# Start-up rework of the blur and binary conv kernel: filter staging and padding, x/band/weight load placement across queues, semaphore split, and output store shares

A Trainium2 kernel in raw Bass, reviewed for correctness before it was run.

## The reference

~~~python
import numpy as np
import jax
import jax.numpy as jnp
def _softmax(x, axis=-1):
    return jax.nn.softmax(x, axis=axis)
def _gelu(x):
    return jax.nn.gelu(x, approximate=True)
def _silu(x):
    return jax.nn.silu(x)
def _sigmoid(x):
    return jax.nn.sigmoid(x)
def _layernorm(x, axis=-1, eps=1e-05):
    m = jnp.mean(x, axis=axis, keepdims=True)
    v = jnp.var(x, axis=axis, keepdims=True)
    return (x - m) / jnp.sqrt(v + eps)
def _scatter_add(tgt, idx, src, axis=0):
    return tgt.at[idx].add(src)
def _segment_sum(src, seg, n):
    return jax.ops.segment_sum(src, seg, n)
kernel_name = 'mk_conv_seq_d2_conv_nchw64_r4_80fe60'
def setup_inputs(seed: int=0):
    np.random.seed(seed)
    _w = jnp.asarray
    def _rec_inputs():
        import jax
        import jax.numpy as jnp
        _gk = jax.random.key(seed)
        x = 1.508e-05 + 1 * jax.random.normal(jax.random.fold_in(_gk, 1), (16, 16, 64, 64), jnp.float32)
        return x
    x = _rec_inputs()
    def _L0_conv_setup():
        import jax, jax.numpy as jnp
        import numpy as np
        from jax import lax
        D = 2
        SIGMA = 2.0
        K = 9
        CH = 16
        PAD = (K - 1) // 2
        STRIDE = 1
        def make_gaussian_filter(sigma, k, channels):
            mean = (k - 1) / 2.0
            c = jnp.arange(k, dtype=jnp.float32) - mean
            g1 = jnp.exp(-c ** 2 / (2.0 * sigma ** 2))
            f = g1[:, None] * g1[None, :]
            f = f / jnp.sum(f)
            return jnp.broadcast_to(f[None, None], (channels, 1, k, k))
        def _blur(x, filt, groups):
            return lax.conv_general_dilated(x, filt, window_strides=(STRIDE, STRIDE), padding=[(PAD, PAD), (PAD, PAD)], dimension_numbers=('NCHW', 'OIHW', 'NCHW'), feature_group_count=groups)
        key = jax.random.key(seed)
        x = jax.random.normal(key, (16, CH, 64, 64), dtype=jnp.float32)
        filt = make_gaussian_filter(SIGMA, K, CH)
        return {'x': x, 'filt': filt}
    _L0_conv_all = _L0_conv_setup()
    _L0_conv_in = {k: v for k, v in _L0_conv_all.items() if k in ('filt',)}
    del _L0_conv_all
    def _L1_conv_setup():
        import jax, jax.numpy as jnp
        import numpy as np
        OUT_CHN, IN_CHN, K = (16, 16, 3)
        STRIDE, PADDING = (1, 1)
        def binary_activation(x):
            out_forward = jnp.sign(x)
            m1 = (x < -1).astype(jnp.float32)
            m2 = (x < 0).astype(jnp.float32)
            m3 = (x < 1).astype(jnp.float32)
            out1 = -1.0 * m1 + (x * x + 2.0 * x) * (1.0 - m1)
            out2 = out1 * m2 + (-x * x + 2.0 * x) * (1.0 - m2)
            out3 = out2 * m3 + 1.0 * (1.0 - m3)
            return jax.lax.stop_gradient(out_forward) - jax.lax.stop_gradient(out3) + out3
        def binarize_weights(weights):
            w = weights.reshape(OUT_CHN, IN_CHN, K, K)
            scale = jnp.mean(jnp.abs(w), axis=(1, 2, 3), keepdims=True)
            scale = jax.lax.stop_gradient(scale)
            bw_no_grad = scale * jnp.sign(w)
            clipped = jnp.clip(w, -1.0, 1.0)
            return jax.lax.stop_gradient(bw_no_grad) - jax.lax.stop_gradient(clipped) + clipped
        key = jax.random.key(seed)
        kx, kw = jax.random.split(key)
        x = jax.random.normal(kx, (16, 16, 56, 56), dtype=jnp.float32)
        weights = jax.random.uniform(kw, (OUT_CHN * IN_CHN * K * K, 1), dtype=jnp.float32) * 0.001
        return {'x': x, 'weights': weights}
    _L1_conv_all = _L1_conv_setup()
    _L1_conv_in = {k: v for k, v in _L1_conv_all.items() if k in ('weights',)}
    del _L1_conv_all
    return {'x': x, 'L0_conv_filt': _L0_conv_in['filt'], 'L1_conv_weights': _L1_conv_in['weights']}
def reference(x, L0_conv_filt, L1_conv_weights):
    import jax
    import jax.numpy as jnp
    def _L0_conv_ref(x, filt):
        import jax, jax.numpy as jnp
        import numpy as np
        from jax import lax
        D = 2
        SIGMA = 2.0
        K = 9
        CH = 16
        PAD = (K - 1) // 2
        STRIDE = 1
        def make_gaussian_filter(sigma, k, channels):
            mean = (k - 1) / 2.0
            c = jnp.arange(k, dtype=jnp.float32) - mean
            g1 = jnp.exp(-c ** 2 / (2.0 * sigma ** 2))
            f = g1[:, None] * g1[None, :]
            f = f / jnp.sum(f)
            return jnp.broadcast_to(f[None, None], (channels, 1, k, k))
        def _blur(x, filt, groups):
            return lax.conv_general_dilated(x, filt, window_strides=(STRIDE, STRIDE), padding=[(PAD, PAD), (PAD, PAD)], dimension_numbers=('NCHW', 'OIHW', 'NCHW'), feature_group_count=groups)
        y = _blur(x, filt, CH)
        ones = jnp.ones((1, 1) + x.shape[2:], dtype=x.dtype)
        w = _blur(ones, filt[:1], 1)
        return y / w
    def _L1_conv_ref(x, weights):
        import jax, jax.numpy as jnp
        import numpy as np
        OUT_CHN, IN_CHN, K = (16, 16, 3)
        STRIDE, PADDING = (1, 1)
        def binary_activation(x):
            out_forward = jnp.sign(x)
            m1 = (x < -1).astype(jnp.float32)
            m2 = (x < 0).astype(jnp.float32)
            m3 = (x < 1).astype(jnp.float32)
            out1 = -1.0 * m1 + (x * x + 2.0 * x) * (1.0 - m1)
            out2 = out1 * m2 + (-x * x + 2.0 * x) * (1.0 - m2)
            out3 = out2 * m3 + 1.0 * (1.0 - m3)
            return jax.lax.stop_gradient(out_forward) - jax.lax.stop_gradient(out3) + out3
        def binarize_weights(weights):
            w = weights.reshape(OUT_CHN, IN_CHN, K, K)
            scale = jnp.mean(jnp.abs(w), axis=(1, 2, 3), keepdims=True)
            scale = jax.lax.stop_gradient(scale)
            bw_no_grad = scale * jnp.sign(w)
            clipped = jnp.clip(w, -1.0, 1.0)
            return jax.lax.stop_gradient(bw_no_grad) - jax.lax.stop_gradient(clipped) + clipped
        bw = binarize_weights(weights)
        xa = binary_activation(x)
        y = jax.lax.conv_general_dilated(xa, bw, window_strides=(STRIDE, STRIDE), padding=[(PADDING, PADDING), (PADDING, PADDING)], dimension_numbers=('NCHW', 'OIHW', 'NCHW'))
        return y
    def _gn(v, G=32, eps=1e-05):
        B_, C_, H_, W_ = v.shape
        g = v.reshape(B_, G, C_ // G, H_, W_)
        m = jnp.mean(g, axis=(2, 3, 4), keepdims=True)
        s = jnp.var(g, axis=(2, 3, 4), keepdims=True)
        return ((g - m) / jnp.sqrt(s + eps)).reshape(v.shape)
    def _ln_c(v, eps=1e-06):
        m = jnp.mean(v, axis=1, keepdims=True)
        s = jnp.var(v, axis=1, keepdims=True)
        return (v - m) / jnp.sqrt(s + eps)
    def _ln_t(v, eps=1e-05):
        m = jnp.mean(v, axis=-1, keepdims=True)
        s = jnp.var(v, axis=-1, keepdims=True)
        return (v - m) / jnp.sqrt(s + eps)
    def _to_tokens(v):
        B_, C_, H_, W_ = v.shape
        return v.reshape(B_, C_, H_ * W_).transpose(0, 2, 1)
    def _from_tokens(t, like):
        B_, C_, H_, W_ = like.shape
        return t.transpose(0, 2, 1).reshape(B_, C_, H_, W_)
    x = _L0_conv_ref(x, L0_conv_filt)
    x = _L1_conv_ref(x, L1_conv_weights)
    return x
_drawn_inputs = setup_inputs
def setup_inputs(seed=0):
    import zlib
    import numpy as np
    out = dict(_drawn_inputs(seed))
    spreads = {}
    factors = {}
    for name, (base, spread) in spreads.items():
        noise = np.random.default_rng([zlib.crc32(name.encode()), seed]).standard_normal(out[name].shape)
        drawn = base * np.exp(spread * noise) if base else spread * noise
        out[name] = jnp.asarray(drawn.astype(out[name].dtype))
    for name, factor in factors.items():
        out[name] = (out[name] * factor).astype(out[name].dtype)
    return out
~~~

## The kernel before

This version passed the check below.

~~~python
import concourse.bass as bass
from concourse import mybir
from contextlib import ExitStack
def blur_binary_conv(nc, x, filt, weights, out):
    f32, i32, f8 = mybir.dt.float32, mybir.dt.int32, mybir.dt.float8e4
    ALU, ACT, AX = mybir.AluOpType, mybir.ActivationFunctionType, mybir.AxisListType
    B, C, H, W = x.shape
    K1 = filt.shape[2]
    K2 = 3
    CO = out.shape[1]
    PAD1 = K1 // 2
    S = 8
    NT = H // S
    NI = NT + 1
    SR, RQ = 2, 4
    GROUPS = C // 4
    PAIRS = C // 2
    HALVES = 2
    TH = NT // HALVES
    N = TH * NT * B
    STEPS = HALVES * GROUPS
    ROWS1 = 2 * S + S - 1
    ROW0 = S - 1
    PITCH = ROWS1 * S * 2
    TABLE = S * PITCH
    SLOTS = S + 2
    RUN = N // 4
    SLOT = 2 * S * RUN
    PAIR = SLOTS * SLOT
    WRAP = (TH - 1) * NT * B // 4
    R2, Q2 = 4, 2
    WINDOWS = 4
    GB = 4
    KINDS = 3
    MAIN, FROM_ABOVE, FROM_BELOW = range(KINDS)
    WLEN = KINDS * WINDOWS * 128
    RING, Y_RING = 4, 3
    KL = 4
    WARM_UP = 34
    COQ = 4
    table = nc.dram_tensor("filter_table", (C * TABLE,), f32)
    sign_words = nc.dram_tensor("sign_words", (HALVES * PAIRS * PAIR,), f32)
    weight_words = nc.dram_tensor("weight_words", (C * R2 * Q2 * WLEN // 4,), f32)
    ctx = ExitStack()
    with ctx:
        def sb(name, shape, dt):
            return ctx.enter_context(nc.sbuf_tensor(name, shape, dt))
        def sem(name):
            return ctx.enter_context(nc.semaphore(name))
        filt_pad = sb("filt_pad", [C, K1, 3 * S], f32)
        table_sb = sb("table_sb", [C, S, K1, S, 2], f32)
        w_in = sb("w_in", [C, CO, K2, K2], f32)
        w_out = sb("w_out", [128, C * K2 * K2], f32)
        w_abs = sb("w_abs", [128, C * K2 * K2], f32)
        w_sum = sb("w_sum", [128, 1], f32)
        scale = sb("scale", [128, 1], f32)
        w_rows = sb("w_rows", [C, R2, Q2, KINDS, WINDOWS, 128], f8)
        w_band = sb("w_band", [128, KINDS, WINDOWS, 128], f8)
        zeros = sb("zeros", [HALVES * PAIRS, 2 * S * NT * B // 4], f32)
        x_raw = sb("x_raw", [128, GROUPS, NI, RQ, W], f32)
        x_edge = sb("x_edge", [128, GROUPS, 2, NI, RQ, S], f32)
        x_t = sb("x_t", [128, GROUPS, NI, NI, 32], f32)
        bands = sb("bands", [128, 2 * GROUPS, 2, 64, 2], f32)
        idle_sign = sb("idle_sign", [C, 1], f32)
        idle = sb("idle", [128, N], mybir.dt.bfloat16)
        ones_raw = sb("ones_raw", [128, 2, RQ, S], f32)
        ones_cols = sb("ones_cols", [128, 2, 32], f32)
        ones_t = sb("ones_t", [128, NI, NI], f32)
        flip_cols = sb("flip_cols", [128, NT * NT], i32)
        flip = sb("flip", [128, HALVES, TH * NT, B // 4], i32)
        sg = sb("sg", [128, HALVES, PAIRS, N], f8)
        taps = sb("taps", [128, HALVES, GB, 4, N], f8)
        y_cols = sb("y_cols", [128, Y_RING, N], f32)
        y_sb = sb("y_sb", [128, HALVES, CO // COQ, 2, S, W], f32)
        ps_a = [[ctx.enter_context(nc.psum_tensor(f"ps_a{a}{i}", [128, N], f32)) for i in range(2)]
                for a in range(2)]
        ps_b = [ctx.enter_context(nc.psum_tensor(f"ps_b{i}", [128, N], f32)) for i in range(RING)]
        filt_pad_zeroed, filt_loaded, w_loaded = sem("filt_pad_zeroed"), sem("filt_loaded"), sem("w_loaded")
        table_zeroed, table_filled, table_stored = sem("table_zeroed"), sem("table_filled"), sem("table_stored")
        pads_zeroed, edges_zeroed, edges_ready = sem("pads_zeroed"), sem("edges_zeroed"), sem("edges_ready")
        x_pool_loaded = sem("x_pool_loaded")
        x_loaded = [sem(f"x_loaded{G}") for G in range(GROUPS)]
        bands_loaded = [sem(f"bands_loaded{G}") for G in range(GROUPS)]
        tiles_ready = sem("tiles_ready")
        ones_set, ones_cut, ones_turned, ones_filled, ones_ready = (
            sem("ones_set"), sem("ones_cut"), sem("ones_turned"), sem("ones_filled"), sem("ones_ready"))
        idle_zeroed, sign_table_loaded = sem("idle_zeroed"), sem("sign_table_loaded")
        norm_done, flip_cols_ready, flip_ready = sem("norm_done"), sem("flip_cols_ready"), sem("flip_ready")
        abs_ready, sum_ready, scale_ready = sem("abs_ready"), sem("sum_ready"), sem("scale_ready")
        w_rows_zeroed, w_signs_placed, w_rows_ready = (
            sem("w_rows_zeroed"), sem("w_signs_placed"), sem("w_rows_ready"))
        w_rows_stored, w_band_loaded = sem("w_rows_stored"), sem("w_band_loaded")
        zeros_ready, slots_zeroed = sem("zeros_ready"), sem("slots_zeroed")
        sums_done, signs_taken, signs_ready = sem("sums_done"), sem("signs_taken"), sem("signs_ready")
        signs_stored = [sem(f"signs_stored{s}") for s in range(STEPS)]
        wraps_stored = [sem(f"wraps_stored{s}") for s in range(STEPS)]
        taps_loaded = [sem(f"taps_loaded{h}") for h in range(HALVES)]
        y_summed, y_scaled, y_turned = sem("y_summed"), sem("y_scaled"), sem("y_turned")
        sp_stored, act_stored, pool_stored = sem("sp_stored"), sem("act_stored"), sem("pool_stored")
        block = ctx.enter_context(nc.Block())
        def group(h, g):
            return [(h, g, j) for j in range(2)]
        SEAM = group(0, 0) + group(0, 1) + group(0, 2)
        LATE = group(0, 3) + [b for g in range(GB) for b in group(1, g)]
        BANKS = SEAM + LATE
        ORDER = [(0, 0), (1, 0), (0, 1), (0, 2), (1, 1), (0, 3), (1, 2), (1, 3)]
        def step(h, G):
            return ORDER.index((h, G))
        def stored(s):
            return (16 * 4, 16 * 4) if s < STEPS - 1 else (16 * 6, 16 * 2)
        def load_x(eng, G, a, sr, u, done=None):
            p = 64 * a + 32 * sr
            first = 1 if sr == 0 else 0
            eng.dma_start(x_raw[p + u:p + 32:2, G, first:first + NT].rearrange("i t r w -> i t (r w)"),
                          bass.AP(x.tensor, ((4 * G + 2 * a + u) * H + RQ * (1 - sr)) * W,
                                  [[C * H * W, B], [S * W, NT], [1, RQ * W]])
                          ).then_inc(x_loaded[G] if done is None else done, 16)
        def filter_columns(odd, d):
            return (table_sb[:, :, :, KL * odd:KL * odd + KL, d],
                    bass.AP(filt_pad, S - 1 + S * d - 2 * (KL - 1) - odd,
                            [[K1 * 3 * S, C], [1, S], [3 * S, K1], [2, KL]]))
        def load_bands(eng, G, halves=range(2)):
            eng.wait_ge(table_zeroed, 16)
            eng.wait_ge(table_stored, 16)
            for u in range(2):
                for a in halves:
                    eng.dma_start(bands[64 * a:64 * a + 64, 2 * G + u].rearrange("k r m d -> k (r m d)"),
                                  bass.AP(table, (4 * G + 2 * a + u) * TABLE,
                                          [[2 * S, S], [PITCH, S], [1, 256]])).then_inc(bands_loaded[G], 16)
        X_PARTS = [(a, sr, u) for a in range(2) for sr in range(2) for u in range(2)]
        FIRST = 5
        def wait_x(eng, G):
            if G == 0:
                eng.wait_ge(x_pool_loaded, 16 * (8 - FIRST))
            eng.wait_ge(x_loaded[G], 16 * (8 if G else FIRST))
        def store_signs(eng, h, G, a):
            for u in range(2):
                eng.dma_start(bass.AP(sign_words, (h * PAIRS + 2 * G + a) * PAIR + SLOT + u * S * RUN,
                                      [[SLOT, S], [RUN, S], [1, RUN]]),
                              sg[64 * u:64 * u + 64, h, 2 * G + a].bitcast(f32)
                              ).then_inc(signs_stored[step(h, G)], 16)
        def store_wrap_above(eng, h, G, done):
            for u in range(2):
                eng.dma_start(bass.AP(sign_words, (h * PAIRS + 2 * G) * PAIR + 9 * SLOT + u * S * RUN + RUN - WRAP,
                                      [[RUN, S], [PAIR, 2], [1, WRAP]]),
                              sg[64 * u:64 * u + S, h, 2 * G:2 * G + 2, 0:4 * WRAP].bitcast(f32)
                              ).then_inc(done[step(h, G)], 16)
        def store_wrap_below(eng, h, G):
            for u in range(2):
                eng.dma_start(bass.AP(sign_words, (h * PAIRS + 2 * G) * PAIR + u * S * RUN,
                                      [[RUN, S], [PAIR, 2], [1, WRAP]]),
                              sg[64 * u + 64 - S:64 * u + 64, h, 2 * G:2 * G + 2, N - 4 * WRAP:N].bitcast(f32)
                              ).then_inc(wraps_stored[step(h, G)], 16)
        def load_taps(eng, h, G):
            eng.wait_ge(signs_stored[step(h, G)], stored(step(h, G))[0])
            eng.wait_ge(wraps_stored[step(h, G)], stored(step(h, G))[1])
            for a in range(2):
                p = 16 * (2 * G + a)
                eng.dma_start(taps[p:p + 16, h].rearrange("k g j n -> k g (j n)").bitcast(f32),
                              bass.AP(sign_words, (h * PAIRS + 2 * G + a) * PAIR,
                                      [[4 * RUN, 16], [2 * SLOT, GB], [1, 4 * RUN]])
                              ).then_inc(taps_loaded[h], 16)
        STAGES = [(h, gp) for h in range(HALVES) for gp in range(2)]
        QUARTERS = [(q, tb) for q in range(COQ) for tb in range(2)]
        def store_stage(eng, h, gp, share, done):
            last = max(BANKS.index(b) for b in group(h, 2 * gp) + group(h, 2 * gp + 1))
            eng.wait_ge(y_turned, 2 * (last + 1))
            for q, tb in share:
                for tq in range(2):
                    t = TH * h + 2 * tb + tq
                    eng.dma_start(
                        bass.AP(out.tensor, (q * (CO // COQ) * H + t * S + 4 * gp) * W,
                                [[CO * H * W, B], [H * W, CO // COQ], [1, 4 * W]]),
                        y_sb[32 * q + tb:32 * q + 32:2, h, :, tq, 4 * gp:4 * gp + 4].rearrange(
                            "i c r w -> i c (r w)")).then_inc(done, 16)
        @block.sync
        def _(sp):
            sp.wait_ge(filt_pad_zeroed, 1)
            sp.dma_start(filt_pad[:, :, S - 1:S - 1 + K1], filt.rearrange("c a h w -> (c a) h w")
                         ).then_inc(filt_loaded, 16)
            for part in X_PARTS[:FIRST]:
                load_x(sp, 0, *part)
            load_bands(sp, 0, (0,))
            for part in X_PARTS[:4]:
                load_x(sp, 1, *part)
            load_bands(sp, 1, (0,))
            for part in X_PARTS[:4]:
                load_x(sp, 2, *part)
            for part in X_PARTS:
                load_x(sp, 3, *part)
            for s, (h, G) in enumerate(ORDER):
                sp.wait_ge(signs_ready, s + 1)
                store_signs(sp, h, G, 0)
                if s == 0:
                    sp.wait_ge(slots_zeroed, 32)
                elif s < STEPS - 1:
                    load_taps(sp, *ORDER[s - 1])
            store_wrap_above(sp, *ORDER[-1], signs_stored)
            load_taps(sp, *ORDER[-1])
            for h, gp in STAGES[:-1]:
                store_stage(sp, h, gp, QUARTERS[:4], sp_stored)
            store_stage(sp, *STAGES[-1], QUARTERS[:3], sp_stored)
            sp.wait_ge(sp_stored, 16 * (3 * 8 + 6))
        @block.gpsimd
        def _(pool):
            for part in X_PARTS[FIRST:]:
                load_x(pool, 0, *part, x_pool_loaded)
            def pads(groups, n):
                nc.gpsimd.memset(x_edge[:, groups].rearrange("p g e t r q -> p (g e t r q)"), 0.0
                                 ).then_inc(edges_zeroed, 1)
                pool.wait_ge(edges_zeroed, n)
                for a in range(2):
                    p = 64 * a
                    nc.gpsimd.memset(x_raw[p:p + 32, groups, 0].rearrange("p g r w -> p g (r w)"), 0.0
                                     ).then_inc(pads_zeroed, 1)
                    nc.gpsimd.memset(x_raw[p + 32:p + 64, groups, NT].rearrange("p g r w -> p g (r w)"), 0.0
                                     ).then_inc(pads_zeroed, 1)
            def edges(G):
                wait_x(pool, G)
                pool.wait_ge(pads_zeroed, 8 if G else 4)
                nc.gpsimd.tensor_copy(x_edge[:, G, 0, :, :, PAD1:].rearrange("p t r q -> p (t r) q"),
                                      x_raw[:, G, :, :, 0:PAD1].rearrange("p t r q -> p (t r) q")
                                      ).then_inc(edges_ready, 1)
                nc.gpsimd.tensor_copy(x_edge[:, G, 1, :, :, 0:PAD1].rearrange("p t r q -> p (t r) q"),
                                      x_raw[:, G, :, :, W - PAD1:].rearrange("p t r q -> p (t r) q")
                                      ).then_inc(edges_ready, 1)
            pads(slice(0, 1), 1)
            edges(0)
            pool.dma_start(w_in[:, :, :, :].rearrange("c o y x -> c o (y x)"),
                           bass.AP(weights.tensor, 0, [[K2 * K2, C], [C * K2 * K2, CO], [1, K2 * K2]])
                           ).then_inc(w_loaded, 16)
            pool.dma_start(w_out[:, :],
                           bass.AP(weights.tensor, 0, [[C * K2 * K2, CO], [0, 128 // CO], [1, C * K2 * K2]])
                           ).then_inc(w_loaded, 16)
            pads(slice(1, GROUPS), 2)
            nc.gpsimd.memset(zeros[:, :], 0.0).then_inc(zeros_ready, 1)
            nc.gpsimd.memset(w_rows[:, :, :, :, :, :].rearrange("c r q k w m -> c (r q k w m)").bitcast(f32), 0.0
                             ).then_inc(w_rows_zeroed, 1)
            edges(1)
            load_bands(pool, 2)
            pool.wait_ge(zeros_ready, 1)
            for offset in (9 * SLOT, RUN - NT * B // 4):
                pool.dma_start(bass.AP(sign_words, offset,
                                       [[PAIR, HALVES * PAIRS], [RUN, 2 * S], [1, NT * B // 4]]),
                               zeros[:, :].rearrange("p (k n) -> p k n", k=2 * S)).then_inc(slots_zeroed, 16)
            def store_wraps(s):
                pool.wait_ge(signs_ready, s + 1)
                store_wrap_above(pool, *ORDER[s], wraps_stored)
                store_wrap_below(pool, *ORDER[s])
            store_wraps(0)
            edges(2)
            load_bands(pool, 3)
            store_wraps(1)
            edges(3)
            pool.wait_ge(w_signs_placed, 16)
            for kind, to, of in ((FROM_ABOVE, 1, 3), (FROM_BELOW, 2, 0)):
                nc.gpsimd.tensor_copy(w_rows[:, to, :, kind].rearrange("c q w m -> c q (w m)"),
                                      w_rows[:, of, :, MAIN].rearrange("c q w m -> c q (w m)")
                                      ).then_inc(w_rows_ready, 1)
            store_wraps(2)
            pool.wait_ge(w_rows_ready, 2)
            for u in range(2):
                pool.dma_start(bass.AP(weight_words, u * Q2 * WLEN // 4,
                                       [[R2 * 2 * Q2 * WLEN // 4, PAIRS], [2 * Q2 * WLEN // 4, R2],
                                        [1, Q2 * WLEN // 4]]),
                               w_rows[u::2].rearrange("c r q k w m -> c r (q k w m)").bitcast(f32)
                               ).then_inc(w_rows_stored, 16)
            store_wraps(3)
            pool.wait_ge(w_rows_stored, 32)
            pool.dma_start(w_band[:, :, :, :].rearrange("p k w m -> p (k w m)").bitcast(f32),
                           bass.AP(weight_words, 0, [[WLEN // 4, 128], [1, WLEN // 4]])
                           ).then_inc(w_band_loaded, 16)
            for s in range(4, STEPS - 1):
                store_wraps(s)
            pool.wait_ge(signs_ready, STEPS)
            store_wrap_below(pool, *ORDER[-1])
            for h, gp in STAGES[:-1]:
                store_stage(pool, h, gp, QUARTERS[4:], pool_stored)
            store_stage(pool, *STAGES[-1], QUARTERS[3:6], pool_stored)
            pool.wait_ge(pool_stored, 16 * (3 * 8 + 6))
        @block.vector
        def _(dve):
            nc.vector.memset(filt_pad[:, :, :], 0.0).then_inc(filt_pad_zeroed, 1)
            nc.vector.memset(idle[:, :].bitcast(f32), 0.0).then_inc(idle_zeroed, 1)
            dve.wait_ge(filt_loaded, 16)
            for d in range(2):
                nc.vector.tensor_copy(*filter_columns(0, d)).then_inc(table_filled, 1)
            def turn(G, rows=slice(0, NI)):
                wait_x(dve, G)
                dve.wait_ge(pads_zeroed, 8 if G else 4)
                nc.vector.transpose(x_t[:, G, 1:NT, rows],
                                    x_raw[:, G, rows, :, PAD1:W - PAD1].rearrange("p t r (j q) -> p j (t r) q", q=S)
                                    ).then_inc(tiles_ready, 1)
                dve.wait_ge(edges_ready, 2 * G + 2)
                for e in range(2):
                    nc.vector.transpose(x_t[:, G, e * NT, rows],
                                        x_edge[:, G, e, rows].rearrange("p t r q -> p t (r q)")
                                        ).then_inc(tiles_ready, 1)
            def ones():
                nc.vector.memset(ones_raw[:, :, :, :], 1.0).then_inc(ones_set, 1)
                dve.wait_ge(ones_set, 1)
                nc.vector.memset(ones_raw[:, 0, :, 0:PAD1], 0.0).then_inc(ones_cut, 1)
                nc.vector.memset(ones_raw[:, 1, :, PAD1:], 0.0).then_inc(ones_cut, 1)
                dve.wait_ge(ones_cut, 2)
                nc.vector.transpose(ones_cols[:, :, :], ones_raw[:, :, :, :].rearrange("p e r q -> p e (r q)")
                                    ).then_inc(ones_turned, 1)
                nc.vector.memset(ones_t[:, :, :], 1.0).then_inc(ones_turned, 1)
                dve.wait_ge(ones_turned, 2)
                for e in range(2):
                    nc.vector.tensor_copy(ones_t[:, e * NT], ones_cols[:, e, 0:NI]).then_inc(ones_filled, 1)
                dve.wait_ge(ones_filled, 2)
                nc.vector.memset(ones_t[0:32, :, 0], 0.0).then_inc(ones_ready, 1)
                nc.vector.memset(ones_t[32:64, :, NT], 0.0).then_inc(ones_ready, 1)
            def flips():
                dve.wait_ge(norm_done, 1)
                nc.vector.tensor_scalar(flip_cols[:, :], ps_b[0][:, 0:NT * NT], 0.0, -2139062144.0,
                                        ALU.is_lt, ALU.mult).then_inc(flip_cols_ready, 1)
                dve.wait_ge(flip_cols_ready, 1)
                nc.vector.tensor_copy(flip[:, :, :, :].rearrange("p h t w -> p (h t) w"),
                                      flip_cols[:, :, None].to_broadcast([128, NT * NT, B // 4])
                                      ).then_inc(flip_ready, 1)
                dve.wait_ge(flip_ready, 1)
            def weight_scales():
                dve.wait_ge(w_loaded, 32)
                nc.vector.scalar_tensor_tensor(out=w_abs[:, :], in0=w_out[:, :], scalar=-1.0,
                                               in1=w_out[:, :], op0=ALU.mult, op1=ALU.max
                                               ).then_inc(abs_ready, 1)
                dve.wait_ge(abs_ready, 1)
                nc.vector.reduce_sum(w_sum[:, :], w_abs[:, :], axis=AX.X).then_inc(sum_ready, 1)
                dve.wait_ge(sum_ready, 1)
                nc.vector.tensor_scalar(scale[:, :], w_sum[:, :], 1.0 / (C * K2 * K2), None, ALU.mult
                                        ).then_inc(scale_ready, 1)
            def divide(s):
                h, G = ORDER[s]
                dve.wait_ge(signs_taken, 2 * s + 2)
                pair = sg[:, h, 2 * G:2 * G + 2].bitcast(i32)
                nc.vector.tensor_tensor(
                    pair, pair,
                    flip[:, h].rearrange("p t w -> p (t w)")[:, None, :].to_broadcast([128, 2, N // 4]),
                    ALU.bitwise_xor).then_inc(signs_ready, 1)
            def turn_back(b, h, g, j):
                dve.wait_ge(y_scaled, b + 1)
                for tq in range(2):
                    nc.vector.transpose(
                        y_sb[:, h, :, tq, 2 * g:2 * g + 2].rearrange("p c r (t j k) -> p t c r j k", j=2, k=4)[
                            :, :, :, :, j],
                        y_cols[:, b % Y_RING].rearrange("p (b q t i) -> p q t i b", b=2, q=2, t=NT)[:, tq]
                    ).then_inc(y_turned, 1)
            turn(0, slice(0, TH + 1))
            ones()
            turn(0, slice(TH + 1, NI))
            turn(1)
            flips()
            divide(0)
            divide(1)
            turn(2)
            divide(2)
            turn(3)
            divide(3)
            weight_scales()
            for s in range(4, STEPS):
                divide(s)
            for b, bank in enumerate(BANKS):
                turn_back(b, *bank)
        @block.scalar
        def _(act_e):
            act_e.wait_ge(idle_zeroed, 1)
            act_e.dma_start(bass.AP(table, 0, [[PITCH, C * S], [PITCH - ROW0 * 2 * S, 2], [1, ROW0 * 2 * S]]),
                            idle[:, 0:2 * 2 * ROW0 * 2 * S].bitcast(f32).rearrange("p (e n) -> p e n", e=2)
                            ).then_inc(table_zeroed, 16)
            nc.scalar.activation(idle_sign[:, :], idle[0:C, 0:1], ACT.Sign).then_inc(sign_table_loaded, 1)
            act_e.wait_ge(filt_loaded, 16)
            for d in range(2):
                to, of = filter_columns(1, d)
                nc.scalar.activation(to, of, ACT.Copy).then_inc(table_filled, 1)
            act_e.wait_ge(table_filled, 4)
            act_e.dma_start(bass.AP(table, ROW0 * 2 * S, [[TABLE, C], [PITCH, S], [1, K1 * 2 * S]]),
                            table_sb[:, :, :, :, :].rearrange("c q r k d -> c q (r k d)")).then_inc(table_stored, 16)
            load_bands(act_e, 0, (1,))
            for part in X_PARTS[4:]:
                load_x(act_e, 1, *part)
            load_bands(act_e, 1, (1,))
            for part in X_PARTS[4:]:
                load_x(act_e, 2, *part)
            def place_weight_signs():
                act_e.wait_ge(w_loaded, 32)
                act_e.wait_ge(w_rows_zeroed, 1)
                for rho in range(2):
                    for kappa in range(4):
                        for first in range(2):
                            s = first + kappa + 1
                            taps_x = slice(0, K2, 2) if first == 0 else slice(1, 2)
                            nw = 2 - first
                            rows = w_rows[:, :, s % 2, MAIN, s // 2:s // 2 + nw, 4 * rho + kappa::8]
                            r0 = R2 - 1 - rho
                            nc.scalar.activation(
                                rows[:, r0 - K2 + 1:r0 + 1].rearrange("c r w o -> c w r o"),
                                w_in[:, :, ::-1, taps_x].rearrange("c o y x -> c x y o"),
                                ACT.Sign, saturate=False).then_inc(w_signs_placed, 1)
            def take_signs(s):
                h, G = ORDER[s]
                for a in range(2):
                    act_e.wait_ge(sums_done, 2 * s + a + 1)
                    nc.scalar.activation(sg[:, h, 2 * G + a], ps_a[a][s % 2][:, :], ACT.Sign, saturate=False
                                         ).then_inc(signs_taken, 1)
            def send_signs(s):
                act_e.wait_ge(signs_ready, s + 1)
                store_signs(act_e, *ORDER[s], 1)
            def scale_sums(b):
                act_e.wait_ge(y_summed, b + 1)
                if b >= Y_RING:
                    act_e.wait_ge(y_turned, 2 * (b - Y_RING + 1))
                nc.scalar.activation(y_cols[:, b % Y_RING], ps_b[b % RING][:, :], ACT.Copy, scale=scale[:, 0:1]
                                     ).then_inc(y_scaled, 1)
            for s in range(STEPS):
                take_signs(s)
                send_signs(s)
                if s == 0:
                    place_weight_signs()
            load_taps(act_e, *ORDER[-2])
            act_e.wait_ge(scale_ready, 1)
            for b in range(len(BANKS)):
                scale_sums(b)
            store_stage(act_e, *STAGES[-1], QUARTERS[6:], act_stored)
            act_e.wait_ge(act_stored, 16 * 4)
        @block.tensor
        def _(pe):
            def blur(s):
                h, G = ORDER[s]
                if h == 0:
                    pe.wait_ge(bands_loaded[G], 16 * 4)
                    pe.wait_ge(tiles_ready, 3 * G + 6 if G else 3)
                elif G == 0:
                    pe.wait_ge(tiles_ready, 6)
                if s >= 2:
                    pe.wait_ge(signs_taken, 2 * (s - 2) + 2)
                shifts = [(dr, dc) for dr in range(2) for dc in range(2)]
                for i, (dr, dc) in enumerate(shifts):
                    for a in range(2):
                        rows = slice(64 * a, 64 * a + 64)
                        for u in range(2):
                            last = nc.tensor.matmul(
                                ps_a[a][s % 2][64 * u:64 * u + 64, :],
                                bands[rows, 2 * G + u, dr, :, dc],
                                x_t[rows, G, dc:dc + NT, TH * h + dr:TH * h + dr + TH, u::2].rearrange(
                                    "p j t i -> p t j i"),
                                start=(i == 0), stop=(i == len(shifts) - 1))
                        if i == len(shifts) - 1:
                            last.then_inc(sums_done, 1)
            def norm():
                pe.wait_ge(ones_ready, 2)
                for i, (dr, dc) in enumerate([(dr, dc) for dr in range(2) for dc in range(2)]):
                    for u in range(2):
                        last = nc.tensor.matmul(
                            ps_b[0][64 * u:64 * u + 64, 0:NT * NT], bands[0:64, 0, dr, :, dc],
                            ones_t[0:64, dc:dc + NT, dr:dr + NT].rearrange("p j t -> p t j"),
                            start=(i == 0), stop=(i == 3))
                last.then_inc(norm_done, 1)
            def window(j, w):
                col = 2 * j - 1 + w
                if col < 0:
                    return col % 4, slice(1, NT), slice(0, NT - 1)
                if col > 3:
                    return col % 4, slice(0, NT - 1), slice(1, NT)
                return col, slice(0, NT), slice(0, NT)
            def bank_sums(b, h, g, j):
                if b >= RING:
                    pe.wait_ge(y_scaled, b - RING + 1)
                elif b == 0:
                    pe.wait_ge(flip_ready, 1)
                bank = ps_b[b % RING][:, :].rearrange("m (t j i) -> m t j i", t=TH, j=NT)
                more = None
                if (h, g) == (0, GB - 1):
                    more = FROM_BELOW, 1, 0, slice(TH - 1, TH), slice(0, 1)
                if (h, g) == (1, 0):
                    more = FROM_ABOVE, 0, GB - 1, slice(0, 1), slice(TH - 1, TH)
                order = (1, 2, 0, 3)
                for w in order:
                    col, o, r = window(j, w)
                    last = nc.tensor.matmul(
                        bank[:, :, o], w_band[:, MAIN, w],
                        taps[:, h, GB - 1 - g, KL - 1 - col].rearrange("k (t j i) -> k t j i", t=TH, j=NT)[:, :, r],
                        start=(w == order[0]), stop=(w == order[-1] and more is None), skip_group_check=True)
                if more is not None:
                    kind, h2, g2, to, of = more
                    for w in order:
                        col, o, r = window(j, w)
                        last = nc.tensor.matmul(
                            bank[:, to, o], w_band[:, kind, w],
                            taps[:, h2, GB - 1 - g2, KL - 1 - col].rearrange("k (t j i) -> k t j i", t=TH, j=NT)[:, of, r],
                            start=False, stop=(w == order[-1]), skip_group_check=True)
                last.then_inc(y_summed, 1)
            def warm_up():
                pe.wait_ge(idle_zeroed, 1)
                for _ in range(WARM_UP):
                    nc.tensor.matmul(ps_b[RING - 1][:, :], idle[:, 0:128], idle[:, :], start=True, stop=True)
            warm_up()
            blur(0)
            norm()
            for s in range(1, STEPS):
                blur(s)
            pe.wait_ge(w_band_loaded, 16)
            pe.wait_ge(taps_loaded[0], 16 * PAIRS)
            for b, bank in enumerate(SEAM):
                bank_sums(b, *bank)
            pe.wait_ge(taps_loaded[1], 16 * PAIRS)
            for b, bank in enumerate(LATE):
                bank_sums(len(SEAM) + b, *bank)
_INS = ["x", "L0_conv_filt", "L1_conv_weights"]
def kernel(**inputs):
    import numpy as _np
    import concourse.bacc as _bacc
    from concourse import mybir as _mybir
    from concourse.bass_utils import run_bass_kernel_spmd as _run
    nc = _bacc.Bacc("TRN2", target_bir_lowering=False, num_devices=1)
    arrays, args = {}, []
    for name in _INS:
        a = _np.ascontiguousarray(inputs[name])
        arrays[f"in_{name}_dram"] = a
        args.append(nc.dram_tensor(f"in_{name}_dram", a.shape, _mybir.dt.from_np(a.dtype), kind="ExternalInput").ap())
    dt = _mybir.dt.from_np(_np.dtype("float32"))
    args.append(nc.dram_tensor("out_0_dram", inputs["x"].shape, dt, kind="ExternalOutput").ap())
    blur_binary_conv(nc, *args)
    r = _run(nc, [arrays], core_ids=[0])
    return r.results[0]["out_0_dram"]
~~~

## The change

The filter now lands contiguously in a new `filt_sb` tile and the vector engine copies it into the zeroed `filt_pad`, so the filter DMA can start at once. All of x is issued from the sync queue. Band loads move mostly to the gpsimd queue, with the first group's second half on the scalar queue under its own semaphore. Weight loads, the `w_rows` clear, the all-ones tile and the weight signs move earlier, so they fill the wait for x.

~~~diff
--- before.py
+++ after.py
@@ -46,8 +46,9 @@
         def sb(name, shape, dt):
             return ctx.enter_context(nc.sbuf_tensor(name, shape, dt))
         def sem(name):
             return ctx.enter_context(nc.semaphore(name))
+        filt_sb = sb("filt_sb", [C, K1, K1], f32)
         filt_pad = sb("filt_pad", [C, K1, 3 * S], f32)
         table_sb = sb("table_sb", [C, S, K1, S, 2], f32)
         w_in = sb("w_in", [C, CO, K2, K2], f32)
         w_out = sb("w_out", [128, C * K2 * K2], f32)
@@ -74,13 +75,13 @@
         y_sb = sb("y_sb", [128, HALVES, CO // COQ, 2, S, W], f32)
         ps_a = [[ctx.enter_context(nc.psum_tensor(f"ps_a{a}{i}", [128, N], f32)) for i in range(2)]
                 for a in range(2)]
         ps_b = [ctx.enter_context(nc.psum_tensor(f"ps_b{i}", [128, N], f32)) for i in range(RING)]
-        filt_pad_zeroed, filt_loaded, w_loaded = sem("filt_pad_zeroed"), sem("filt_loaded"), sem("w_loaded")
+        filt_pad_zeroed, filt_padded, filt_loaded, w_loaded = sem("filt_pad_zeroed"), sem("filt_padded"), sem("filt_loaded"), sem("w_loaded")
         table_zeroed, table_filled, table_stored = sem("table_zeroed"), sem("table_filled"), sem("table_stored")
         pads_zeroed, edges_zeroed, edges_ready = sem("pads_zeroed"), sem("edges_zeroed"), sem("edges_ready")
-        x_pool_loaded = sem("x_pool_loaded")
         x_loaded = [sem(f"x_loaded{G}") for G in range(GROUPS)]
+        first_bands_loaded = sem("first_bands_loaded")
         bands_loaded = [sem(f"bands_loaded{G}") for G in range(GROUPS)]
         tiles_ready = sem("tiles_ready")
         ones_set, ones_cut, ones_turned, ones_filled, ones_ready = (
             sem("ones_set"), sem("ones_cut"), sem("ones_turned"), sem("ones_filled"), sem("ones_ready"))
@@ -107,33 +108,28 @@
         def step(h, G):
             return ORDER.index((h, G))
         def stored(s):
             return (16 * 4, 16 * 4) if s < STEPS - 1 else (16 * 6, 16 * 2)
-        def load_x(eng, G, a, sr, u, done=None):
+        def load_x(eng, G, a, sr, u):
             p = 64 * a + 32 * sr
             first = 1 if sr == 0 else 0
             eng.dma_start(x_raw[p + u:p + 32:2, G, first:first + NT].rearrange("i t r w -> i t (r w)"),
                           bass.AP(x.tensor, ((4 * G + 2 * a + u) * H + RQ * (1 - sr)) * W,
                                   [[C * H * W, B], [S * W, NT], [1, RQ * W]])
-                          ).then_inc(x_loaded[G] if done is None else done, 16)
+                          ).then_inc(x_loaded[G], 16)
         def filter_columns(odd, d):
             return (table_sb[:, :, :, KL * odd:KL * odd + KL, d],
                     bass.AP(filt_pad, S - 1 + S * d - 2 * (KL - 1) - odd,
                             [[K1 * 3 * S, C], [1, S], [3 * S, K1], [2, KL]]))
-        def load_bands(eng, G, halves=range(2)):
+        def load_bands(eng, G, halves=range(2), done=None):
             eng.wait_ge(table_zeroed, 16)
             eng.wait_ge(table_stored, 16)
             for u in range(2):
                 for a in halves:
                     eng.dma_start(bands[64 * a:64 * a + 64, 2 * G + u].rearrange("k r m d -> k (r m d)"),
                                   bass.AP(table, (4 * G + 2 * a + u) * TABLE,
-                                          [[2 * S, S], [PITCH, S], [1, 256]])).then_inc(bands_loaded[G], 16)
-        X_PARTS = [(a, sr, u) for a in range(2) for sr in range(2) for u in range(2)]
-        FIRST = 5
-        def wait_x(eng, G):
-            if G == 0:
-                eng.wait_ge(x_pool_loaded, 16 * (8 - FIRST))
-            eng.wait_ge(x_loaded[G], 16 * (8 if G else FIRST))
+                                          [[2 * S, S], [PITCH, S], [1, 256]])
+                                  ).then_inc(bands_loaded[G] if done is None else done, 16)
         def store_signs(eng, h, G, a):
             for u in range(2):
                 eng.dma_start(bass.AP(sign_words, (h * PAIRS + 2 * G + a) * PAIR + SLOT + u * S * RUN,
                                       [[SLOT, S], [RUN, S], [1, RUN]]),
@@ -174,21 +170,14 @@
                         y_sb[32 * q + tb:32 * q + 32:2, h, :, tq, 4 * gp:4 * gp + 4].rearrange(
                             "i c r w -> i c (r w)")).then_inc(done, 16)
         @block.sync
         def _(sp):
-            sp.wait_ge(filt_pad_zeroed, 1)
-            sp.dma_start(filt_pad[:, :, S - 1:S - 1 + K1], filt.rearrange("c a h w -> (c a) h w")
-                         ).then_inc(filt_loaded, 16)
-            for part in X_PARTS[:FIRST]:
-                load_x(sp, 0, *part)
-            load_bands(sp, 0, (0,))
-            for part in X_PARTS[:4]:
-                load_x(sp, 1, *part)
-            load_bands(sp, 1, (0,))
-            for part in X_PARTS[:4]:
-                load_x(sp, 2, *part)
-            for part in X_PARTS:
-                load_x(sp, 3, *part)
+            sp.dma_start(filt_sb[:, :, :], filt.rearrange("c a h w -> (c a) h w")).then_inc(filt_loaded, 16)
+            for G in range(GROUPS):
+                for a in range(2):
+                    for sr in range(2):
+                        for u in range(2):
+                            load_x(sp, G, a, sr, u)
             for s, (h, G) in enumerate(ORDER):
                 sp.wait_ge(signs_ready, s + 1)
                 store_signs(sp, h, G, 0)
                 if s == 0:
@@ -197,15 +186,19 @@
                     load_taps(sp, *ORDER[s - 1])
             store_wrap_above(sp, *ORDER[-1], signs_stored)
             load_taps(sp, *ORDER[-1])
             for h, gp in STAGES[:-1]:
-                store_stage(sp, h, gp, QUARTERS[:4], sp_stored)
+                store_stage(sp, h, gp, QUARTERS[:3], sp_stored)
             store_stage(sp, *STAGES[-1], QUARTERS[:3], sp_stored)
-            sp.wait_ge(sp_stored, 16 * (3 * 8 + 6))
+            sp.wait_ge(sp_stored, 16 * (3 * 6 + 6))
         @block.gpsimd
         def _(pool):
-            for part in X_PARTS[FIRST:]:
-                load_x(pool, 0, *part, x_pool_loaded)
+            pool.dma_start(w_in[:, :, :, :].rearrange("c o y x -> c o (y x)"),
+                           bass.AP(weights.tensor, 0, [[K2 * K2, C], [C * K2 * K2, CO], [1, K2 * K2]])
+                           ).then_inc(w_loaded, 16)
+            pool.dma_start(w_out[:, :],
+                           bass.AP(weights.tensor, 0, [[C * K2 * K2, CO], [0, 128 // CO], [1, C * K2 * K2]])
+                           ).then_inc(w_loaded, 16)
             def pads(groups, n):
                 nc.gpsimd.memset(x_edge[:, groups].rearrange("p g e t r q -> p (g e t r q)"), 0.0
                                  ).then_inc(edges_zeroed, 1)
                 pool.wait_ge(edges_zeroed, n)
@@ -215,30 +208,22 @@
                                      ).then_inc(pads_zeroed, 1)
                     nc.gpsimd.memset(x_raw[p + 32:p + 64, groups, NT].rearrange("p g r w -> p g (r w)"), 0.0
                                      ).then_inc(pads_zeroed, 1)
             def edges(G):
-                wait_x(pool, G)
+                pool.wait_ge(x_loaded[G], 16 * 8)
                 pool.wait_ge(pads_zeroed, 8 if G else 4)
                 nc.gpsimd.tensor_copy(x_edge[:, G, 0, :, :, PAD1:].rearrange("p t r q -> p (t r) q"),
                                       x_raw[:, G, :, :, 0:PAD1].rearrange("p t r q -> p (t r) q")
                                       ).then_inc(edges_ready, 1)
                 nc.gpsimd.tensor_copy(x_edge[:, G, 1, :, :, 0:PAD1].rearrange("p t r q -> p (t r) q"),
                                       x_raw[:, G, :, :, W - PAD1:].rearrange("p t r q -> p (t r) q")
                                       ).then_inc(edges_ready, 1)
             pads(slice(0, 1), 1)
-            edges(0)
-            pool.dma_start(w_in[:, :, :, :].rearrange("c o y x -> c o (y x)"),
-                           bass.AP(weights.tensor, 0, [[K2 * K2, C], [C * K2 * K2, CO], [1, K2 * K2]])
-                           ).then_inc(w_loaded, 16)
-            pool.dma_start(w_out[:, :],
-                           bass.AP(weights.tensor, 0, [[C * K2 * K2, CO], [0, 128 // CO], [1, C * K2 * K2]])
-                           ).then_inc(w_loaded, 16)
             pads(slice(1, GROUPS), 2)
             nc.gpsimd.memset(zeros[:, :], 0.0).then_inc(zeros_ready, 1)
-            nc.gpsimd.memset(w_rows[:, :, :, :, :, :].rearrange("c r q k w m -> c (r q k w m)").bitcast(f32), 0.0
-                             ).then_inc(w_rows_zeroed, 1)
-            edges(1)
-            load_bands(pool, 2)
+            load_bands(pool, 0, (0,))
+            edges(0)
+            load_bands(pool, 1)
             pool.wait_ge(zeros_ready, 1)
             for offset in (9 * SLOT, RUN - NT * B // 4):
                 pool.dma_start(bass.AP(sign_words, offset,
                                        [[PAIR, HALVES * PAIRS], [RUN, 2 * S], [1, NT * B // 4]]),
@@ -246,48 +231,50 @@
             def store_wraps(s):
                 pool.wait_ge(signs_ready, s + 1)
                 store_wrap_above(pool, *ORDER[s], wraps_stored)
                 store_wrap_below(pool, *ORDER[s])
-            store_wraps(0)
-            edges(2)
-            load_bands(pool, 3)
-            store_wraps(1)
-            edges(3)
+            edges(1)
+            load_bands(pool, 2)
             pool.wait_ge(w_signs_placed, 16)
             for kind, to, of in ((FROM_ABOVE, 1, 3), (FROM_BELOW, 2, 0)):
                 nc.gpsimd.tensor_copy(w_rows[:, to, :, kind].rearrange("c q w m -> c q (w m)"),
                                       w_rows[:, of, :, MAIN].rearrange("c q w m -> c q (w m)")
                                       ).then_inc(w_rows_ready, 1)
-            store_wraps(2)
+            store_wraps(0)
             pool.wait_ge(w_rows_ready, 2)
             for u in range(2):
                 pool.dma_start(bass.AP(weight_words, u * Q2 * WLEN // 4,
                                        [[R2 * 2 * Q2 * WLEN // 4, PAIRS], [2 * Q2 * WLEN // 4, R2],
                                         [1, Q2 * WLEN // 4]]),
                                w_rows[u::2].rearrange("c r q k w m -> c r (q k w m)").bitcast(f32)
                                ).then_inc(w_rows_stored, 16)
-            store_wraps(3)
+            edges(2)
+            load_bands(pool, 3)
             pool.wait_ge(w_rows_stored, 32)
             pool.dma_start(w_band[:, :, :, :].rearrange("p k w m -> p (k w m)").bitcast(f32),
                            bass.AP(weight_words, 0, [[WLEN // 4, 128], [1, WLEN // 4]])
                            ).then_inc(w_band_loaded, 16)
-            for s in range(4, STEPS - 1):
+            store_wraps(1)
+            edges(3)
+            for s in range(2, STEPS - 1):
                 store_wraps(s)
             pool.wait_ge(signs_ready, STEPS)
             store_wrap_below(pool, *ORDER[-1])
             for h, gp in STAGES[:-1]:
-                store_stage(pool, h, gp, QUARTERS[4:], pool_stored)
+                store_stage(pool, h, gp, QUARTERS[3:], pool_stored)
             store_stage(pool, *STAGES[-1], QUARTERS[3:6], pool_stored)
-            pool.wait_ge(pool_stored, 16 * (3 * 8 + 6))
+            pool.wait_ge(pool_stored, 16 * (3 * 10 + 6))
         @block.vector
         def _(dve):
             nc.vector.memset(filt_pad[:, :, :], 0.0).then_inc(filt_pad_zeroed, 1)
             nc.vector.memset(idle[:, :].bitcast(f32), 0.0).then_inc(idle_zeroed, 1)
             dve.wait_ge(filt_loaded, 16)
+            nc.vector.tensor_copy(filt_pad[:, :, S - 1:S - 1 + K1], filt_sb[:, :, :]).then_inc(filt_padded, 1)
+            dve.wait_ge(filt_padded, 1)
             for d in range(2):
                 nc.vector.tensor_copy(*filter_columns(0, d)).then_inc(table_filled, 1)
             def turn(G, rows=slice(0, NI)):
-                wait_x(dve, G)
+                dve.wait_ge(x_loaded[G], 16 * 8)
                 dve.wait_ge(pads_zeroed, 8 if G else 4)
                 nc.vector.transpose(x_t[:, G, 1:NT, rows],
                                     x_raw[:, G, rows, :, PAD1:W - PAD1].rearrange("p t r (j q) -> p j (t r) q", q=S)
                                     ).then_inc(tiles_ready, 1)
@@ -345,10 +332,12 @@
                         y_sb[:, h, :, tq, 2 * g:2 * g + 2].rearrange("p c r (t j k) -> p t c r j k", j=2, k=4)[
                             :, :, :, :, j],
                         y_cols[:, b % Y_RING].rearrange("p (b q t i) -> p q t i b", b=2, q=2, t=NT)[:, tq]
                     ).then_inc(y_turned, 1)
+            ones()
+            nc.vector.memset(w_rows[:, :, :, :, :, :].rearrange("c r q k w m -> c (r q k w m)").bitcast(f32), 0.0
+                             ).then_inc(w_rows_zeroed, 1)
             turn(0, slice(0, TH + 1))
-            ones()
             turn(0, slice(TH + 1, NI))
             turn(1)
             flips()
             divide(0)
@@ -368,21 +357,16 @@
             act_e.dma_start(bass.AP(table, 0, [[PITCH, C * S], [PITCH - ROW0 * 2 * S, 2], [1, ROW0 * 2 * S]]),
                             idle[:, 0:2 * 2 * ROW0 * 2 * S].bitcast(f32).rearrange("p (e n) -> p e n", e=2)
                             ).then_inc(table_zeroed, 16)
             nc.scalar.activation(idle_sign[:, :], idle[0:C, 0:1], ACT.Sign).then_inc(sign_table_loaded, 1)
-            act_e.wait_ge(filt_loaded, 16)
+            act_e.wait_ge(filt_padded, 1)
             for d in range(2):
                 to, of = filter_columns(1, d)
                 nc.scalar.activation(to, of, ACT.Copy).then_inc(table_filled, 1)
             act_e.wait_ge(table_filled, 4)
             act_e.dma_start(bass.AP(table, ROW0 * 2 * S, [[TABLE, C], [PITCH, S], [1, K1 * 2 * S]]),
                             table_sb[:, :, :, :, :].rearrange("c q r k d -> c q (r k d)")).then_inc(table_stored, 16)
-            load_bands(act_e, 0, (1,))
-            for part in X_PARTS[4:]:
-                load_x(act_e, 1, *part)
-            load_bands(act_e, 1, (1,))
-            for part in X_PARTS[4:]:
-                load_x(act_e, 2, *part)
+            load_bands(act_e, 0, (1,), first_bands_loaded)
             def place_weight_signs():
                 act_e.wait_ge(w_loaded, 32)
                 act_e.wait_ge(w_rows_zeroed, 1)
                 for rho in range(2):
@@ -411,13 +395,12 @@
                 if b >= Y_RING:
                     act_e.wait_ge(y_turned, 2 * (b - Y_RING + 1))
                 nc.scalar.activation(y_cols[:, b % Y_RING], ps_b[b % RING][:, :], ACT.Copy, scale=scale[:, 0:1]
                                      ).then_inc(y_scaled, 1)
+            place_weight_signs()
             for s in range(STEPS):
                 take_signs(s)
                 send_signs(s)
-                if s == 0:
-                    place_weight_signs()
             load_taps(act_e, *ORDER[-2])
             act_e.wait_ge(scale_ready, 1)
             for b in range(len(BANKS)):
                 scale_sums(b)
@@ -427,9 +410,11 @@
         def _(pe):
             def blur(s):
                 h, G = ORDER[s]
                 if h == 0:
-                    pe.wait_ge(bands_loaded[G], 16 * 4)
+                    if G == 0:
+                        pe.wait_ge(first_bands_loaded, 16 * 2)
+                    pe.wait_ge(bands_loaded[G], 16 * (4 if G else 2))
                     pe.wait_ge(tiles_ready, 3 * G + 6 if G else 3)
                 elif G == 0:
                     pe.wait_ge(tiles_ready, 6)
                 if s >= 2:
~~~

## The check

The check is the build for the chip, then a run in the instruction-level simulator with its race detector on. The run must end, and the outputs must be finite and agree with the reference within bounds. The ways it can end:

A. it passes
B. a data race: two accesses to the same memory (SBUF, PSUM or DRAM) that nothing orders, a PSUM bank conflict among them
C. a semaphore race: a wait that different increments can meet, or an increment or clear that is not ordered with a wait and can change what the wait sees
D. deadlock or hang: instructions wait on each other for ever, whether the build finds the cycle, the simulator stops, or the run times out
E. NaN or inf turns up in an output or on the way
F. wrong values: finite, but they differ from the reference by more than the check allows
G. a read of memory that was never written or still holds another tile's data, or an access out of bounds
H. the build refuses the kernel: no space, an operand or instruction that the hardware rules do not allow, or a check of the builder such as low-precision accumulation
I. the chip stops the program with an error

## The review, before the run

**Filter padding (least trusted).** `nc.vector.memset(filt_pad[:, :, :], 0.0).then_inc(filt_pad_zeroed, 1)` writes the whole tile. `nc.vector.tensor_copy(filt_pad[:, :, S - 1:S - 1 + K1], filt_sb[:, :, :])` then writes columns 7..15 of the same rows.

Before the change, sync held the filter DMA with `sp.wait_ge(filt_pad_zeroed, 1)`, and the vector engine waited on `filt_loaded`. That ordered memset, load and reads. In the new version no engine waits on `filt_pad_zeroed`.

Only `dve.wait_ge(filt_loaded, 16)` stands between the two writes. It is raised by a sync DMA that no longer depends on the vector engine. The `idle` memset lies between them too, but the vector engine never waits for it. So this is a write-after-write pair on one pipelined engine, ordered by issue order only.

Every comparable pair elsewhere has its own wait. `ones_set` stands between two memsets of `ones_raw`, `ones_filled` before the last `ones_t` memsets, and `edges_zeroed` between the `x_edge` memset and its copies.

The zero margins are also read by `filter_columns` on both the vector and scalar engines. `filt_padded` proves the copy, but reaches the memset only if completion order is trusted. Executed in order, the values would be right, so the exposure is to the race detector.

**`pads_zeroed`.** Both `pads` calls now precede `edges(0)`, so eight increments may be under way while pool and vector wait for 4. All eight come from gpsimd in order, and the first four belong to group 0. `tiles_ready` and `edges_ready` already rely on such ordered counts. Safe.

**Bands.**
- Group 0: gpsimd gives `bands_loaded[0]` 2×16, scalar gives `first_bands_loaded` 2×16, and PE waits for both.
- Groups 1–3: four gpsimd DMAs each, wait 64.
- Every load waits for `table_zeroed` and `table_stored`. The zero runs (0..111 and 256..367 of each 368-word row) miss the filter run (112..255).
- `norm` uses `bands[0:64, 0]`, covered by the waits in `blur(0)`.

**x loads.** Eight sync DMAs per group raise `x_loaded[G]` to 128, and both readers wait for 128. The pad memsets touch tile 0 or tile `NT`, which the DMAs do not write.

**`w_rows`.** The vector memset raises `w_rows_zeroed`. Scalar waits for it and for `w_loaded` 32, then gives 2·4·2 = 16 increments. Gpsimd waits for 16 before its copies, and for `w_rows_ready` 2 before storing. Ordered throughout.

**Deadlock.**
- `ones()` and the `w_rows` memset need nothing outside the vector engine, so scalar passes `place_weight_signs`.
- Gpsimd finishes `edges(1)` before `store_wraps(0)`, which needs `divide(0)`, which needs `turn(1)` and so `edges_ready` 4. Satisfied.
- `edges(2)` precedes `store_wraps(1)`, which needs `divide(1)`, issued before `turn(2)`.
- `edges(3)` follows, and `turn(3)` needs its count of 8. No cycle.

**Sign scratch.** The zero fills use columns 0..31 and 96..127 of their slots; the wraps use 32..127 and 0..95. They are disjoint, and sync waits for `slots_zeroed` 32 before any tap load.

**Output stores.** Sync makes 3·6+6, gpsimd 3·10+6 and scalar 4 DMAs. Each stage covers all eight quarters once, and the final waits match.

**Space, shapes, numerics.** `filt_sb` adds 324 bytes per partition to roughly 181 KiB, under the about 208 KiB usable that the Trainium skill's SBUF page gives. The copy is [16, 9, 9] on both sides. Convolution arithmetic, PSUM reuse and sign handling are unchanged.

The doubt left is whether the detector accepts program order for two overlapping vector writes. The self-waits elsewhere suggest that it does not.

Chances: A 35%, B 54%, C 4%, D 2%, E 1%, F 1%, G 1%, H 1%, I 1%.

Forecast: B

## The result

The version failed with a data race.

~~~text
RaceCondition: Single-core race (core 0)
WRITE(filt_pad) without proper synchronization with prior op WRITE(filt_pad) which is DVE instruction #1, but this WRITE is only synchronized with DVE instructions through #0.
Prior Instruction I-316 : DVE Memset out=[dt.float32@filt_pad_set:[[216, 16], [1, 216]]] mode=Const constant=0  update:S[filt_pad_zeroed]++1
Current Instruction I-319 : DVE TensorCopy wait:S[filt_loaded]>=16 out=[dt.float32@filt_pad_set+7:[[216, 16], [24, 9], [1, 9]]] in=[dt.float32@filt_sb_set:[[81, 16], [1, 81]]]  update:S[filt_padded]++1
~~~

## The repair

A later version passed the same check. Against the failing version:

~~~diff
--- before.py
+++ after.py
@@ -218,7 +218,9 @@
                                       x_raw[:, G, :, :, W - PAD1:].rearrange("p t r q -> p (t r) q")
                                       ).then_inc(edges_ready, 1)
             pads(slice(0, 1), 1)
+            pool.wait_ge(pads_zeroed, 4)
             pads(slice(1, GROUPS), 2)
+            pool.wait_ge(pads_zeroed, 8)
             nc.gpsimd.memset(zeros[:, :], 0.0).then_inc(zeros_ready, 1)
             load_bands(pool, 0, (0,))
             edges(0)
@@ -267,6 +269,7 @@
         def _(dve):
             nc.vector.memset(filt_pad[:, :, :], 0.0).then_inc(filt_pad_zeroed, 1)
             nc.vector.memset(idle[:, :].bitcast(f32), 0.0).then_inc(idle_zeroed, 1)
+            dve.wait_ge(filt_pad_zeroed, 1)
             dve.wait_ge(filt_loaded, 16)
             nc.vector.tensor_copy(filt_pad[:, :, S - 1:S - 1 + K1], filt_sb[:, :, :]).then_inc(filt_padded, 1)
             dve.wait_ge(filt_padded, 1)
~~~

## Which parts matter

Each of these was run through the same check:

- only the part of the repair at lines 221 to 222 (from `pads(slice(1, GROUPS), 2)`) of the failing version: failed with a data race, as before
- only the part of the repair at lines 270 to 270 (from `dve.wait_ge(filt_loaded, 16)`) of the failing version: failed with a data race ("RaceCondition: Serialization hazard (Pool instruction with Q7 core 0 writing SBUF partitions 32-47 then Pool instruction with Q7 core 2 writing SBUF partitions 32-47): the earlier instruction is Pool instruction #9 and engine Pool is only synchronized with Pool instructions through #7 when the current instruction issues; two Q7 cores both reading, or both writing, the same 16 SBUF partitions at the same time can corrupt data and hang the Pool engine (seen on trn2 hardware). Make the Pool engine wait for the earlier instruction's completion before it issu")

## Why

**The reported fault.** The vector engine issues three writes near its start: the `filt_pad` memset, the `idle` memset, and the new `nc.vector.tensor_copy(filt_pad[:, :, S - 1:S - 1 + K1], filt_sb[:, :, :])`. The copy overwrites columns 7 to 15 of each padded row, all of which the memset also writes.

In the earlier version, sync held the filter DMA behind `sp.wait_ge(filt_pad_zeroed, 1)`. A vector wait on `filt_loaded` therefore also implied that the memset had completed. The change drops that wait, because the DMA now targets `filt_sb`. `filt_loaded` then says nothing about the vector engine, and no instruction waits on `filt_pad_zeroed` any more.

The tool's numbers say the same. The memset is DVE instruction #1, the copy carries only `wait:S[filt_loaded]>=16`, and it is synchronized "through #0". For the detector, issue order on the vector engine does not count as ordering.

**A second fault behind it.** With only the vector wait added, the `filt_pad` message disappears and the check fails on the Pool engine instead. The same change made this fault.

Previously `edges(0)` stood between the two `pads` calls, and its `pool.wait_ge(pads_zeroed, 8 if G else 4)` waited for the first four `x_raw` memsets. The change moved `edges(0)` after both calls.

The message has Q7 core 0 writing partitions 32-47, then core 2 writing them. The Pool instruction that starts at partition 32 is the `x_raw[p + 32:p + 64, groups, NT]` memset with `a` equal to 0. It appears that cores are counted from an instruction's start partition, so core 0 takes 32-47 there. In a 128-partition instruction, core 2 takes them. The tensors may differ; the hazard is over partitions.

Inside `pads`, the engine has waited for the `x_edge` memset. The memset at partition 0 is one instruction later and the one at partition 32 is two later. That matches "#9" against "through #7".

Two later places meet the pattern:
- the second call's `x_edge` memset, after the first call's `x_raw` memsets;
- the `edges(0)` copies, after the second call's `x_raw` memsets, since `edges(0)` waits only for 4.

The first comes earlier in code and is the likelier one reported.

**The repair.** `dve.wait_ge(filt_pad_zeroed, 1)` makes the copy wait for the memset's completion. It is a real order, and it cures the first fault. It does not touch the Pool fault.

`pool.wait_ge(pads_zeroed, 4)` and `pool.wait_ge(pads_zeroed, 8)` order the two Pool pairs above. Alone they leave the original race "as before". So both parts of the repair are needed, and neither part is idle at that grain.

The two Pool waits were only run together. By the code each closes its own pair, but either one without the other is not run.

## On a chip

For `filt_pad`, nothing shown proves harm: the Trainium skill's page "VectorE: DVE Perf Modes" measures stale same-engine reads after writes, not two overlapping writes, and here the `idle` memset and a wait for a DMA lie between. For the Pool pair, the tool message says such overlap can corrupt data and hang the engine, seen on trn2 hardware; the Trainium skill's "GPSIMD Engine Reference" agrees that consecutive Pool instructions are no barrier between Q7 cores.

## The review in hindsight

The review chose the right letter and the exact pair. The deciding step was asking who still waits on `filt_pad_zeroed`, finding "no engine", and seeing that `filt_loaded` had lost its link to the memset. It also used the file's own habit, such as `ones_set` between two memsets, to judge that issue order would not be accepted.

It has one real flaw. Under `pads_zeroed` it wrote "All eight come from gpsimd in order, and the first four belong to group 0", and closed the item with "Safe." That checked the semaphore count but assumed Pool instructions are ordered among themselves.

It noted that both `pads` calls now precede `edges(0)`, yet did not ask which wait had been lost from between them. The diff shows it: the `pads_zeroed` wait inside `edges(0)` used to separate the 32-partition `x_raw` memsets from the next 128-partition `x_edge` memset. The rule that Pool instructions do not synchronise the cores was enough reason to look, though the mapping of core 0 to partitions 32-47 is visible only in the tool message.

## What to carry to other kernels

When a DMA is redirected to a staging buffer, list every order that its old waits supplied indirectly, and look for semaphores that are still incremented but no longer waited on. Give two overlapping writes on the vector engine a completion wait; here the race detector refused issue order even with another instruction between them. When Pool work is reordered, check every pair of Pool instructions that start at different partitions and share some partitions with no completion wait between them, even when other instructions lie between, because different Q7 cores may serve the same partitions. After finding one race, keep looking: the first report can hide a second one from the same change.
